# A change to a kernel

A Trainium2 kernel in raw Bass. Each change is traced through the code before it is run; then its result is given, and at the end why.

## The inputs

From the reference program:

~~~python
kernel_name = 'mk_perceiver_d1_seqx_r4_4f2611'
~~~

The reference program's inputs, by name, type and shape:

~~~text
x: float32 [32, 64, 256]
ctx_1024: float32 [32, 1601, 256]
L0_xattn_W_Q: float32 [256, 256]
L0_xattn_b_Q: float32 [256]
L0_xattn_W_K: float32 [256, 256]
L0_xattn_b_K: float32 [256]
L0_xattn_W_V: float32 [256, 256]
L0_xattn_b_V: float32 [256]
L0_xattn_W_O: float32 [256, 256]
L0_xattn_b_O: float32 [256]
L0_attn_time_decay: float32 [256]
L0_attn_time_first: float32 [256]
L0_attn_time_shift: float32 [1, 1, 256]
L0_attn_Wk: float32 [256, 256]
L0_attn_Wv: float32 [256, 256]
L0_attn_Wr: float32 [256, 256]
L0_attn_Wck: float32 [1024, 256]
L0_attn_Wcv: float32 [256, 1024]
L0_attn_Wcr: float32 [256, 256]
L0_attn_ln1_w: float32 [256]
L0_attn_ln1_b: float32 [256]
L0_attn_ln2_w: float32 [256]
L0_attn_ln2_b: float32 [256]
L0_ffn_fast_b: float32 [16, 16]
L0_ffn_w_fc: float32 [1024, 256]
L0_ffn_w_proj: float32 [256, 1024]
L0_ffn_u: float32 [1024, 16]
L0_ffn_v: float32 [16, 256]
L0_ffn_gate: float32 []
~~~

## The kernel

This version passes the check below. Parts that the changes do not touch are left out, as marked.

~~~python
from contextlib import ExitStack
import concourse.bass as bass
from concourse import mybir
F32 = mybir.dt.float32
F16 = mybir.dt.float16
ALU = mybir.AluOpType
ACT = mybir.ActivationFunctionType
AX = mybir.AxisListType
P = 128
NB, TQ, D = 32, 64, 256
NKEY = 1601
NH, DK = 16, 16
# ... lines 13 to 20 left out
TOK = NB * TQ
NTT = TOK // P
EPS = 1e-5
# ... lines 24 to 35 left out
def key_side_order():
# ... lines 37 to 41 left out
    early, after = 4, 2
# ... lines 43 to 62 left out
    kind, _, j = NUMBERED[m % len(NUMBERED)]
# ... lines 64 to 68 left out
def in_slots():
# ... lines 70 to 72 left out
    done = 0.0
# ... lines 74 to 92 left out
        def sb(name, shape, dt=F32):
            return st.enter_context(nc.sbuf_tensor(name, shape, dt))
# ... lines 95 to 111 left out
def setup_block(nc, x, wq, bq, wk, bk, wv, bv, ident_in, half_in, q_rows,
                ident, ident16, half, halfq, ones, xN, wkh, wkl, wvh, wvl, bq_c, bk_c, bv_c):
    NQ = TOK // 512
    with ExitStack() as st:
        def sb(name, shape, dt):
            return st.enter_context(nc.sbuf_tensor(name, shape, dt))
# ... lines 118 to 123 left out
        mv = sb("mv", [P, NTT, 2], F32)
        power = sb("power", [P, NTT], F32)
        veps = sb("veps", [P, NTT], F32)
        rstd = sb("rstd", [P, NTT], F32)
# ... lines 128 to 136 left out
        stat, aggr, eps_in, rstd_in, normed = sem("stat"), sem("aggr"), sem("eps_in"), sem("rstd_in"), sem("normed")
# ... lines 138 to 237 left out
def attention_block(nc, ctx_in, q_rows, ident, ident16, half, ones, wkh, wkl, wvh, wvl, bk_c, bv_c, combT):
    with ExitStack() as st:
        def sb(name, shape, dt):
            return st.enter_context(nc.sbuf_tensor(name, shape, dt))
# ... lines 242 to 282 left out
        with nc.Block() as block:
# ... lines 284 to 326 left out
            def _(pool):
                def sums(b):
                    for t in range(1, KT):
# ... lines 330 to 337 left out
                        else:
                            pool.wait_ge(acc_done, b.total(KT - 1, t - 1))
                            pool.tensor_tensor(a, a, PR[p_buf(b, t)][0:r, :], ALU.add).then_inc(acc_done, 1)
# ... lines 341 to 349 left out
            def _(act):
# ... lines 351 to 357 left out
                def key_use(q, r, n):
# ... lines 359 to 369 left out
                    if kind == "K":
# ... lines 371 to 373 left out
                        act.activation(Kh[:, o, 512 * g:512 * g + GW[g]], bank[:, 0:GW[g]], ACT.Identity,
                                       bias=bk_c[:, o:o + 1]).then_inc(k_high, 1)
                    else:
# ... lines 377 to 381 left out
                        act.copy(V[q.par][0:r, 2 * u:2 * u + nt, :],
                                 bank[0:r, 0:D * nt].rearrange("p (t d) -> p t d", t=nt)).then_inc(out_ring["V"], 1)
                def step(b, q, r):
                    for t in range(KT):
# ... lines 386 to 390 left out
                        for j in (2 * t, 2 * t + 1):
                            act.wait_ge(scored, b.total(2 * KT, j + 1))
                            act.activation(PR[p_buf(b, t)][0:m, 512 * (j % 2):512 * (j % 2) + 512], sc[j % SC][0:m, :],
                                           ACT.Exp).then_inc(exped, 1)
# ... lines 395 to 416 left out
            def _(dve):
                def split(q, g):
                    w = slice(512 * g, 512 * g + GW[g])
                    dve.wait_ge(ctx_high, q.total(NG, g + 1))
                    dve.tensor_tensor(cTl[q.par][:, :, w], ctxT[q.par][:, :, w], cTh[q.par][:, :, w],
                                      ALU.subtract).then_inc(ctx_split, 1)
                def key_use(q, r, n):
# ... lines 424 to 427 left out
                    if kind == "K":
# ... lines 429 to 434 left out
                        dve.scalar_tensor_tensor(Kl[:, o, w], bank[:, 0:GW[g]], bk_c[:, o:o + 1], Kh[:, o, w],
                                                 ALU.add, ALU.subtract).then_inc(out_ring["K"], 1)
                    elif kind == "B":
                        p, g = a
                        dve.wait_ge(in_ring["B"], q.total(COUNT["B"], j + 1))
                        dve.tensor_reduce(mx[:, p, g:g + 1], bank[:, :], AX.X, ALU.max).then_inc(out_ring["B"], 1)
                    elif kind == "R":
                        h, = a
                        dve.wait_ge(in_ring["R"], q.total(COUNT["R"], j + 1))
                        dve.tensor_reduce(mx[:, 4 * h:4 * h + 4, NG - 1],
                                          bank[:, 0:4 * KLAST].rearrange("p (a k) -> p a k", a=4),
                                          AX.X, ALU.max).then_inc(out_ring["R"], 1)
                        if h == 1:
# ... lines 448 to 451 left out
                            dve.tensor_reduce(nmx[:, :], mx[:, :, :], AX.X, ALU.max, negate=True).then_inc(maxed, 1)
                            dve.wait_ge(maxed, q.total(3, 1))
                            dve.tensor_scalar(mparts[:, :, 0], nmx[:, :], MSC, None, ALU.mult).then_inc(maxed, 1)
                            dve.wait_ge(maxed, q.total(3, 2))
                            dve.scalar_tensor_tensor(mparts[:, :, 1], nmx[:, :], MSC, mparts[:, :, 0],
                                                     ALU.mult, ALU.subtract).then_inc(maxed, 1)
# ... lines 458 to 464 left out
                def finish(b):
# ... lines 466 to 468 left out
                    dve.tensor_scalar(s_sel[:], out_ps[:, 1, :, 0:TQ], half[:, 0:1], None, ALU.mult).then_inc(outed, 1)
                    dve.tensor_scalar(o_sel[:], out_ps[:, 0, :, 0:TQ], half[:, 0:1], None, ALU.mult).then_inc(outed, 1)
                    dve.wait_ge(outed, b.total(8, 1))
                    dve.scalar_tensor_tensor(s_all[:], out_ps[:, 1, :, TQ:P], half[:, 1:2], s_sel[:],
                                             ALU.mult, ALU.add).then_inc(outed, 1)
                    dve.wait_ge(outed, b.total(8, 2))
                    dve.scalar_tensor_tensor(o_all[:], out_ps[:, 0, :, TQ:P], half[:, 1:2], o_sel[:],
                                             ALU.mult, ALU.add).then_inc(outed, 1)
                    dve.wait_ge(outed, b.total(8, 3))
                    dve.reciprocal(s_inv[:], s_all[:]).then_inc(outed, 1)
                    dve.wait_ge(outed, b.total(8, 5))
                    dve.tensor_tensor(o_nrm[:], o_all[:], s_inv[:], ALU.mult).then_inc(outed, 1)
                    dve.wait_ge(outed, b.total(8, 6))
                    for c in range(NC):
                        dve.tensor_scalar(combT[:, c, bass.ds(b.n * TQ, TQ)], o_nrm[:, c, :], bv_c[:, c:c + 1],
                                          None, ALU.add).then_inc(outed, 1)
# ... lines 485 to 511 left out
            def _(pe):
                def key_use(q, r, n):
# ... lines 514 to 535 left out
                    elif kind == "V":
                        u, = a
                        ch, cl = cTh[q.par], cTl[q.par]
                        for i in range(2):
# ... lines 540 to 544 left out
                            for c in range(NC):
                                for ct, wt in ((ch, wvh), (ch, wvl), (cl, wvh)):
                                    last = pe.matmul(bank[0:r, D * i:D * i + D], ct[:, c, w], wt[:, c, :],
                                                     start=(c == 0 and ct is ch and wt is wvh),
                                                     stop=(c == NC - 1 and ct is cl))
# ... lines 550 to 602 left out
                def step(prev, b, q, r):
                    for t in range(KT):
                        scores(b, t)
                        uses = SLOTS[t] if q is not None else []
                        first = (len(uses) + 1) // 2
                        for n in uses[:first]:
                            key_use(q, r, n)
                        if t == 0 and prev is not None:
# ... lines 611 to 613 left out
                        for n in uses[first:]:
                            key_use(q, r, n)
                    products(b, KT - 1)
                    if q is not None:
# ... lines 618 to 629 left out
                with pe.Fori(0, (NB - 4) // 2) as k:
# ... lines 631 to 636 left out
GTOK = 256
NS = 2
NGT = TOK // GTOK // NS
GTT = GTOK // P
GB = GTOK // TQ
HID = 1024
NHC = HID // P
NHP = NHC // 2
TRING = 4
TUSES = ([("O", 0), ("Z1", 0), ("X", 0), ("X", 1), ("X", 2), ("Y", 0), ("Z2", 0), ("CR", 0)]
         + [("CK", i) for i in range(NHP)] + [("CV", 0), ("Z3", 0)]
         + [("FC", i) for i in range(NHP)] + [("FP", 0)])
TKINDS = ["O", "Z1", "X", "Y", "Z2", "CR", "CK", "CV", "Z3", "FC", "FP"]
# ... lines 650 to 655 left out
def tail_block(nc, w, out, ident, xN, combT):
    with ExitStack() as st:
        def sb(name, shape, dt=F32):
            return st.enter_context(nc.sbuf_tensor(name, shape, dt))
        def both(name, shape):
            return [sb(f"{name}_{s}", shape) for s in range(NS)]
        def sem(name):
            return st.enter_context(nc.semaphore(name))
        def sems(name):
            return [sem(f"{name}_{s}") for s in range(NS)]
        wo = sb("wo", [P, NC, D])
        wkvr = sb("wkvr", [P, 3, NC, D])
        wcr = sb("wcr", [P, NC, D])
        wck = sb("wck", [P, NC, HID])
        wcv = sb("wcv", [P, NHC, D])
        wfc = sb("wfc", [P, NC, HID])
        wfp = sb("wfp", [P, NHC, D])
        bo_row = sb("bo_row", [P, D])
        cols = sb("cols", [P, 6, NC])
        low_u = sb("low_u", [16, HID])
        low_v = sb("low_v", [16, D])
        fast = sb("fast", [16, 16])
        gate = sb("gate", [16, 1])
        mix = sb("mix", [16, HID])
        ps = [st.enter_context(nc.psum_tensor(f"tps{i}", [P, 512], F32)) for i in range(NS * TRING)]
        weights_in = sem("weights_in")
        weight_block(nc, w, ident, ps, weights_in, wo, wkvr, wcr, wck, wcv, wfc, wfp, bo_row, cols,
# ... lines 683 to 692 stand in the diff
        rw = lT
        rl = [[aT[s], sT[s]] for s in range(NS)]
        cr, crs, cri = ([a[s][:, :, :] for s in range(NS)] for a in (eT, mT, pT))
        bb = both("bb", [P, NC, GTOK])
        nT = both("nT", [P, NC, GTOK])
        low = sb("low", [P, NC, GTOK])
        dd = both("dd", [P, 2, NC, GTOK])
        ee = both("ee", [P, 2, NC, GTOK])
        hid = both("hid", [P, NHC, GTOK])
# ... lines 702 to 713 stand in the diff
            return a[:, :].rearrange("p (n d) -> p n d", n=2)
        def flat(a):
# ... lines 716 to 727 stand in the diff
            def _(sp):
                def store(s, g):
                    sp.wait_ge(free[s]["FP"], g + 1)
                    sp.dma_start(out[bass.ds((NS * g + s) * GTT, GTT), :, :].rearrange("n p d -> p n d"),
                                 res[s][:]).then_inc(stored[s], 16)
                store(0, 0)
                with sp.Fori(1, NGT) as g:
                    store(1, g - 1)
                    store(0, g)
                store(1, NGT - 1)
                for s in range(NS):
                    sp.wait_ge(stored[s], 16 * NGT + 16)
            @block.gpsimd
            def _(pool):
# ... lines 742 to 784 stand in the diff
                    act.wait_ge(full[s][kind], TCOUNT[kind] * g + j + 1)
                    return bank(s, kind, j)
                def affine(s, g, kind, k):
                    b = take(s, g, kind)
                    for c in range(NC):
# ... lines 790 to 797 stand in the diff
                    act.wait_ge(wkv[s], NWKV * g + after)
                    act.activation(ee[s][:], dd[s][:], ACT.Exp).then_inc(exps[s], 1)
# ... lines 800 to 853 stand in the diff
                    dve.wait_ge(ln_stat[s], (NLN * g + k + 1) * GTT)
                    even, odd = stats[s][:, :, 1:3], stats[s][:, :, 4:6]
                    dve.tensor_tensor(m[:, 0, :], even[:, :, 0], odd[:, :, 0], ALU.add).then_inc(ln_aggr[s], 1)
                    dve.tensor_tensor(m[:, 1, :], even[:, :, 0], odd[:, :, 0], ALU.subtract).then_inc(ln_aggr[s], 1)
                    dve.tensor_tensor(m[:, 2, :], even[:, :, 1], odd[:, :, 1], ALU.add).then_inc(ln_aggr[s], 1)
                    dve.wait_ge(ln_aggr[s], (NLN * g + k) * NAG + 3)
                    dve.tensor_scalar(m[:, 3, :], m[:, 0, :], 0.5, None, ALU.mult).then_inc(ln_aggr[s], 1)
                    dve.tensor_tensor(m[:, 4, :], m[:, 1, :], m[:, 1, :], ALU.mult).then_inc(ln_aggr[s], 1)
                    dve.wait_ge(ln_aggr[s], (NLN * g + k) * NAG + 5)
# ... lines 863 to 885 stand in the diff
                def time_mix(s, g):
                    d, h = steps(dT[s]), steps(hT[s])
                    dve.wait_ge(free[s]["Z1"], NC * g + NC)
                    dve.tensor_tensor(d[:, :, 1:TQ], h[:, :, 1:TQ], h[:, :, 0:TQ - 1], ALU.subtract).then_inc(shifted[s], 1)
                    for c in range(NC):
# ... lines 891 to 904 stand in the diff
                    da, db, t = steps(dd[s][:, 0, :, :]), dd[s][:, 1, :, :], steps(top[s])
                    dve.wait_ge(free[s]["X"], 3 * g + 1)
                    dve.tensor_tensor_scan(flat(top[s]), flat(low), flat(kT[s]), 0.0, ALU.min, ALU.max).then_inc(wkv[s], 1)
                    did(s, g, 1)
                    dve.tensor_tensor(da[:, :, 1:TQ], t[:, :, 0:TQ - 1], t[:, :, 1:TQ], ALU.subtract).then_inc(wkv[s], 1)
                    dve.tensor_scalar(da[:, :, 0:1], t[:, :, 0:1], -1.0, None, ALU.mult).then_inc(wkv[s], 1)
                    dve.tensor_tensor(db, kT[s][:], top[s][:], ALU.subtract).then_inc(wkv[s], 1)
                def sum_scan(s, g):
                    ea, eb = ee[s][:, 0, :, :], ee[s][:, 1, :, :]
                    dve.wait_ge(exps[s], NEXP * g + 1)
                    dve.tensor_tensor(steps(eb)[:, :, 0:1], steps(eb)[:, :, 0:1], steps(ea)[:, :, 0:1],
                                      ALU.add).then_inc(wkv[s], 1)
                    did(s, g, 5)
                    dve.memset(steps(ea)[:, :, 0:1], 0.0).then_inc(wkv[s], 1)
                    did(s, g, 6)
                    dve.tensor_tensor_scan(flat(sT[s]), flat(ea), flat(eb), 0.0, ALU.mult, ALU.add).then_inc(wkv[s], 1)
                def log_before(s, g):
                    da, db = dd[s][:, 0, :, :], dd[s][:, 1, :, :]
                    dve.wait_ge(exps[s], NEXP * g + 2)
                    dve.tensor_tensor(steps(bb[s])[:, :, 1:TQ], steps(top[s])[:, :, 0:TQ - 1],
                                      steps(lT[s])[:, :, 0:TQ - 1], ALU.add).then_inc(wkv[s], 1)
                    did(s, g, 8)
                    dve.tensor_tensor(pT[s][:], bb[s][:], kT[s][:], ALU.max).then_inc(wkv[s], 1)
                    did(s, g, 9)
                    dve.tensor_tensor(da, bb[s][:], pT[s][:], ALU.subtract).then_inc(wkv[s], 1)
                    dve.tensor_tensor(db, kT[s][:], pT[s][:], ALU.subtract).then_inc(wkv[s], 1)
                def value_scan(s, g):
# ... lines 932 to 937 stand in the diff
                    dve.tensor_tensor_scan(flat(aT[s]), flat(ea), flat(mT[s]), 0.0, ALU.mult, ALU.add).then_inc(wkv[s], 1)
                    for c in range(NC):
                        dve.scalar_tensor_tensor(pT[s][:, c, :], kT[s][:, c, :], cols[:, 5, c:c + 1], bb[s][:, c, :],
                                                 ALU.add, ALU.max).then_inc(wkv[s], 1)
                    did(s, g, 16)
                    dve.tensor_tensor(da, bb[s][:], pT[s][:], ALU.subtract).then_inc(wkv[s], 1)
                    for c in range(NC):
                        dve.scalar_tensor_tensor(db[:, c, :], kT[s][:, c, :], cols[:, 5, c:c + 1], pT[s][:, c, :],
                                                 ALU.add, ALU.subtract).then_inc(wkv[s], 1)
                def quotient(s, g):
                    ea, eb = ee[s][:, 0, :, :], ee[s][:, 1, :, :]
                    dve.wait_ge(exps[s], NEXP * g + 4)
                    dve.tensor_tensor(steps(nT[s])[:, :, 1:TQ], steps(ea)[:, :, 1:TQ], steps(aT[s])[:, :, 0:TQ - 1],
                                      ALU.mult).then_inc(wkv[s], 1)
                    dve.tensor_tensor(mT[s][:], eb, vT[s][:], ALU.mult).then_inc(wkv[s], 1)
                    dve.tensor_tensor(sT[s][:], ea, eb, ALU.add).then_inc(wkv[s], 1)
# ... lines 954 to 1016 stand in the diff
                    before = tail_before(kind, j)
                    if before:
                        k, m = before
# ... lines 1020 to 1039 stand in the diff
                    for i in range(2):
                        for c in range(NC):
# ... lines 1042 to 1056 stand in the diff
                            last = pe.transpose(b[:, D * n + P * c:D * n + P * c + P], rw[s][:, c, P * n:P * n + P], ident[:])
                    last.then_inc(full[s]["Y"], 1)
                def channel_keys(s, g):
                    pe.wait_ge(mixed[s], 4 * g + 4)
                    by_tokens(s, g, "CR", xT[s], wcr, NC)
                    for i in range(NHP):
                        by_channels(s, g, "CK", i, wck, 2 * i, xT[s])
                def channel_values(s, g):
                    pe.wait_ge(squared[s], 2 * NHP * g + NHP)
                    by_tokens(s, g, "CV", hid[s], wcv, NHC)
                def feed_in(s, g):
# ... lines 1068 to 1100 stand in the diff
    with ExitStack() as st:
        def sem(name):
            return st.enter_context(nc.semaphore(name))
        def sb(name, shape):
            return st.enter_context(nc.sbuf_tensor(name, shape, F32))
        shapes = [(NHC, D), (NC, HID)]
        nat = [sb(f"nat{m}", [P, r, n]) for m, (r, n) in enumerate(shapes)]
        u1 = [sb(f"u1{m}", [P, r, n]) for m, (r, n) in enumerate(shapes)]
        u2 = [sb(f"u2{m}", [P, r, n]) for m, (r, n) in enumerate(shapes)]
        mean = [sb(f"mean{m}", [P, r]) for m, (r, n) in enumerate(shapes)]
        scale = [sb(f"scale{m}", [P, r]) for m, (r, n) in enumerate(shapes)]
        inv = [sb(f"inv{m}", [P, r]) for m, (r, n) in enumerate(shapes)]
        nat_in, low_in, terned, turned, kept, low_ps, low_kept, biased = (
            sem("nat_in"), sem("low_in"), sem("terned"), sem("w_turned"), sem("w_kept"), sem("low_ps"),
            sem("low_kept"), sem("biased"))
        with nc.Block() as block:
            @block.sync
            def _(sp):
                sp.dma_start(nat[0][:], w["w_fc"].rearrange("(r p) n -> p r n", p=P)).then_inc(nat_in, 16)
                sp.dma_start(nat[1][:], w["w_proj"].rearrange("(r p) n -> p r n", p=P)).then_inc(nat_in, 16)
                for dst, name in ((low_u, "u_T"), (low_v, "v"), (fast, "fast_b"), (gate, "gate"), (bo_row, "b_o")):
                    sp.dma_start(dst[:], w[name]).then_inc(low_in, 16)
                sp.dma_start(wo[:], w["w_o"].rearrange("(c p) n -> p c n", p=P)).then_inc(weights_in, 16)
                for m, name in enumerate(("wk_T", "wv_T", "wr_T")):
                    sp.dma_start(wkvr[:, m, :, :], w[name].rearrange("(c p) n -> p c n", p=P)).then_inc(weights_in, 16)
# ... lines 1126 to 1131 left out
            def _(pool):
                pool.wait_ge(low_in, 16 * 5)
                for n in range(NTT):
                    pool.tensor_tensor(xN[:, n, :], xN[:, n, :], bo_row[:], ALU.add).then_inc(biased, 1)
            @block.vector
            def _(dve):
                dve.wait_ge(nat_in, 32)
                done = 0
                for m, (r, n) in enumerate(shapes):
                    dve.tensor_reduce(mean[m][:], nat[m][:], AX.X, ALU.add, apply_absolute_value=True).then_inc(terned, 1)
                    dve.wait_ge(terned, done + 1)
                    dve.tensor_scalar(scale[m][:], mean[m][:], 1.0 / n, 1e-5, ALU.mult, ALU.max).then_inc(terned, 1)
                    dve.wait_ge(terned, done + 2)
                    dve.reciprocal(inv[m][:], scale[m][:]).then_inc(terned, 1)
                    dve.wait_ge(terned, done + 3)
                    for i in range(r):
                        dve.tensor_scalar(u1[m][:, i, :], nat[m][:, i, :], inv[m][:, i:i + 1], -1.0,
                                          ALU.mult, ALU.max).then_inc(terned, 1)
                    dve.wait_ge(terned, done + 3 + r)
                    dve.tensor_scalar(u2[m][:], u1[m][:], 1.0, MAGIC, ALU.min, ALU.add).then_inc(terned, 1)
                    dve.wait_ge(terned, done + 4 + r)
                    dve.scalar_tensor_tensor(u1[m][:], u2[m][:], MAGIC, nat[m][:], ALU.subtract,
                                             ALU.subtract).then_inc(terned, 1)
                    dve.wait_ge(terned, done + 5 + r)
                    dve.tensor_tensor(u2[m][:], u1[m][:], nat[m][:], ALU.add).then_inc(terned, 1)
                    dve.wait_ge(terned, done + 6 + r)
                    for i in range(r):
                        dve.tensor_scalar(u1[m][:, i, :], u2[m][:, i, :], scale[m][:, i:i + 1], None,
                                          ALU.mult).then_inc(terned, 1)
                    done += 6 + 2 * r
                dve.wait_ge(low_in, 16 * 5)
                for i in range(2):
                    dve.wait_ge(low_ps, i + 1)
                    dve.tensor_scalar(mix[:, 512 * i:512 * i + 512], ps[i][0:16, :], gate[:, 0:1], None,
                                      ALU.mult).then_inc(low_kept, 1)
                for b in range(4):
# ... lines 1168 to 1170 left out
                    dve.tensor_tensor(wfc[:, k, 512 * i:512 * i + 512], ps[b][:, :],
                                      wfc[:, k, 512 * i:512 * i + 512], ALU.add).then_inc(low_kept, 1)
            @block.scalar
            def _(act):
# ... lines 1175 to 1178 left out
                for b in range(4):
                    act.wait_ge(turned, 4 + b + 1)
                    act.copy(wfp[:, 2 * b:2 * b + 2, :],
                             ps[4 + b][:, :].rearrange("p (h d) -> p h d", h=2)).then_inc(kept, 1)
            @block.tensor
            def _(pe):
# ... lines 1185 to 1193 left out
                pe.wait_ge(terned, 6 + 2 * NHC)
# ... lines 1195 to 1199 left out
                pe.wait_ge(terned, 12 + 2 * NHC + 2 * NC)
                for b in range(4):
                    pe.wait_ge(kept, b + 1)
                    for h in range(2):
                        for o in range(NC):
                            last = pe.transpose(ps[4 + b][:, D * h + P * o:D * h + P * o + P],
                                                u1[1][:, o, P * (2 * b + h):P * (2 * b + h) + P], ident[:])
                    last.then_inc(turned, 1)
def kernel(**inputs):
# ... lines 1209 to 1217 left out
    first = (_np.arange(P) % 32 < DK).astype(_np.float32)
    data = {
# ... lines 1220 to 1222 left out
        "half": _np.stack([first, 1 - first], axis=1),
        "w_q": a["L0_xattn_W_Q"], "w_k": a["L0_xattn_W_K"], "w_v": a["L0_xattn_W_V"], "w_o": a["L0_xattn_W_O"],
        "b_q": columns(a["L0_xattn_b_Q"]), "b_k": columns(a["L0_xattn_b_K"]), "b_v": columns(a["L0_xattn_b_V"]),
        "b_o": _np.ascontiguousarray(_np.broadcast_to(a["L0_xattn_b_O"], (P, D))),
        "wk_T": turned("L0_attn_Wk"), "wv_T": turned("L0_attn_Wv"), "wr_T": turned("L0_attn_Wr"),
        "wcr_T": turned("L0_attn_Wcr"), "wck_T": turned("L0_attn_Wck"), "wcv_T": turned("L0_attn_Wcv"),
        "cols": _np.ascontiguousarray(_np.stack(
            [columns(a["L0_attn_" + n].reshape(D)) for n in
# ... lines 1231 to 1238 left out
    out = nc.dram_tensor("out_dram", (NTT, P, D), F32, kind="ExternalOutput").ap()
# ... lines 1240 to 1242 left out
~~~

## The check

Each version is built for the chip and then run in the instruction-level simulator with its race detector on. The run must end, and the outputs must be finite and agree with the reference within bounds. A version can fail by a data race, a semaphore race, a deadlock, NaN or inf, wrong values, a read of memory that it has not written, or a refusal by the build. The simulator fills memory that was never written with NaN and refuses most reads of bytes that still belong to an earlier tile.

## Change 1, to the kernel above

~~~diff
--- before.py
+++ after.py
@@ -683,10 +683,13 @@
                      low_u, low_v, fast, gate, mix, xN)
         x1, y, z, y2, xy, x2, res = (both(n, [P, GTT, D]) for n in ("x1", "y", "z", "y2", "xy", "x2", "res"))
         stats = both("tstats", [P, GTT, 6])
-        mv = both("tmv", [P, 6, GTT])
+        mv = both("tmv", [P, 7, GTT])
         veps = both("tveps", [P, GTT])
         rstd = both("trstd", [P, GTT])
+        rn = both("rn", [P, 4, GTT])
         power = sb("tpower", [P, GTT])
+        eps_t = sb("eps_t", [P, GTT])
+        one = sb("one", [P, 1])
         hT, dT, xT, kT, vT, eT = (both(n, [P, NC, GTOK]) for n in ("hT", "dT", "xT", "kT", "vT", "eT"))
         top, sT, lT, pT, aT, mT = (both(n, [P, NC, GTOK]) for n in ("top", "sT", "lT", "pT", "aT", "mT"))
         cb = kT
@@ -702,12 +705,12 @@
         full = [{k: sem(f"full_{k}_{s}") for k in TKINDS} for s in range(NS)]
         free = [{k: sem(f"free_{k}_{s}") for k in TKINDS} for s in range(NS)]
         preset = sem("preset")
-        cb_in = sems("cb_in")
+        cb_in, y_out, again, bb_zero = sems("cb_in"), sems("y_out"), sems("again"), sems("bb_zero")
         ln_stat, ln_aggr, ln_eps, ln_rstd, ln_out = (
             sems(n) for n in ("ln_stat", "ln_aggr", "ln_eps", "ln_rstd", "ln_out"))
         shifted, mixed, wkv, exps, squared, summed, stored, gated = (
             sems(n) for n in ("shifted", "mixed", "wkv", "exps", "squared", "xy_in", "stored", "gated"))
-        NLN, NWKV, NEXP, NAG = 4, 26, 4, 6
+        NLN, NWKV, NEXP, NAG = 3, 25, 6, 6
         def bank(s, kind, j=0):
             return ps[TRING * s + tail_bank(kind, j)]
         def in_two(a):
@@ -716,12 +719,16 @@
             return a[:, :, :].rearrange("p c k -> p (c k)")
         def steps(a):
             return a[:, :, :].rearrange("p c (b t) -> p (c b) t", t=TQ)
-        def both_streams(eng, first, second, pair):
+        def both_streams(eng, entry, first, second, pair):
+            entry(0, 0)
             first(0, 0)
-            pair(1, 0, 0, 0)
-            with eng.Fori(1, NGT) as g:
-                pair(0, g, 1, g - 1)
-                pair(1, g, 0, g)
+            entry(1, 0)
+            pair(1, 0, 0, 0, True)
+            with eng.Fori(1, NGT - 1) as g:
+                pair(0, g, 1, g - 1, True)
+                pair(1, g, 0, g, True)
+            pair(0, NGT - 1, 1, NGT - 2, True)
+            pair(1, NGT - 1, 0, NGT - 1, False)
             second(1, NGT - 1)
         with nc.Block() as block:
             @block.sync
@@ -742,43 +749,44 @@
                 def root(s, g, k):
                     pool.wait_ge(ln_eps[s], NLN * g + k + 1)
                     pool.tensor_tensor(rstd[s][:], veps[s][:], power[:], ALU.pow).then_inc(ln_rstd[s], 1)
-                def square(s, g, r, i):
-                    pool.wait_ge(free[s]["FC" if r else "CK"], NHP * g + i + 1)
-                    pool.tensor_tensor(hid[s][:, 2 * i:2 * i + 2, :], rl[s][i % 2][:], rl[s][i % 2][:],
-                                       ALU.mult).then_inc(squared[s], 1)
+                def root_again(s, g):
+                    r = rn[s]
+                    base = 4 * g
+                    pool.wait_ge(ln_rstd[s], NLN * g + 1)
+                    pool.tensor_tensor(r[:, 0, :], mv[s][:, 6, :], rstd[s][:], ALU.mult).then_inc(again[s], 1)
+                    pool.wait_ge(again[s], base + 1)
+                    pool.tensor_tensor(r[:, 1, :], r[:, 0, :], rstd[s][:], ALU.mult).then_inc(again[s], 1)
+                    pool.wait_ge(again[s], base + 2)
+                    pool.tensor_tensor(r[:, 2, :], r[:, 1, :], eps_t[:], ALU.add).then_inc(again[s], 1)
+                    pool.wait_ge(again[s], base + 3)
+                    pool.tensor_tensor(r[:, 3, :], r[:, 2, :], power[:], ALU.pow).then_inc(again[s], 1)
                 def residuals(s, g):
+                    pool.wait_ge(free[s]["Y"], g + 1)
                     pool.tensor_tensor(xy[s][:], x1[s][:], y2[s][:], ALU.add).then_inc(summed[s], 1)
+                def entry(s, g):
+                    root(s, g, 0)
+                    root_again(s, g)
                 def first(s, g):
-                    for k in range(3):
-                        root(s, g, k)
+                    root(s, g, 1)
                     residuals(s, g)
                 def second(s, g):
-                    for i in range(NHP):
-                        square(s, g, 0, i)
-                    root(s, g, 3)
-                    for i in range(NHP):
-                        square(s, g, 1, i)
-                def pair(x, gx, y, gy):
-                    square(y, gy, 0, 0)
-                    root(x, gx, 0)
-                    square(y, gy, 0, 1)
-                    root(x, gx, 1)
-                    square(y, gy, 0, 2)
-                    square(y, gy, 0, 3)
-                    root(y, gy, 3)
-                    for i in range(NHP):
-                        square(y, gy, 1, i)
-                    root(x, gx, 2)
-                    residuals(x, gx)
+                    root(s, g, 2)
+                def pair(x, gx, y, gy, more):
+                    root(y, gy, 2)
+                    if more:
+                        entry(y, gy + 1)
+                    first(x, gx)
                 for s in range(NS):
                     pool.memset(res[s][:], 0.0).then_inc(stored[s], 16)
                     pool.memset(bb[s][:], 0.0).then_inc(preset, 1)
                     pool.memset(nT[s][:], 0.0).then_inc(preset, 1)
                 pool.memset(power[:], -0.5).then_inc(preset, 1)
+                pool.memset(eps_t[:], EPS).then_inc(preset, 1)
+                pool.memset(one[:], 1.0).then_inc(preset, 1)
                 pool.memset(low[:], 3.0e38).then_inc(preset, 1)
-                pool.wait_ge(preset, 6)
+                pool.wait_ge(preset, 8)
                 pool.memset(steps(low)[:, :, 0:1], 0.0).then_inc(preset, 1)
-                both_streams(pool, first, second, pair)
+                both_streams(pool, entry, first, second, pair)
             @block.scalar
             def _(act):
                 def take(s, g, kind, j=0):
@@ -790,8 +798,9 @@
                         ins = act.activation(hT[s][:, c, :], in_two(b)[:, c, :], ACT.Identity,
                                              bias=cols[:, k + 1, c:c + 1], scale=cols[:, k, c:c + 1])
                         ins.then_inc(free[s][kind], 1)
-                def kvr(s, g):
+                def keys(s, g):
                     act.copy(kT[s][:], in_two(take(s, g, "X", 0))).then_inc(free[s]["X"], 1)
+                def values(s, g):
                     act.copy(vT[s][:], in_two(take(s, g, "X", 1))).then_inc(free[s]["X"], 1)
                     act.activation(eT[s][:], in_two(take(s, g, "X", 2)), ACT.Exp, scale=-1.0).then_inc(free[s]["X"], 1)
                 def exp_pair(s, g, after):
@@ -800,54 +809,74 @@
                 def log(s, g):
                     act.wait_ge(wkv[s], NWKV * g + 7)
                     act.activation(lT[s][:], sT[s][:], ACT.Ln).then_inc(exps[s], 1)
+                def inverse(s, g):
+                    act.wait_ge(wkv[s], NWKV * g + 24)
+                    act.activation(sT[s][:], pT[s][:], ACT.Ln).then_inc(exps[s], 1)
+                    act.wait_ge(exps[s], NEXP * g + 5)
+                    act.activation(bb[s][:], sT[s][:], ACT.Exp, scale=-1.0).then_inc(exps[s], 1)
                 def receptance(s, g):
                     act.activation(cr[s], in_two(take(s, g, "CR")), ACT.Exp, scale=-1.0).then_inc(free[s]["CR"], 1)
-                def relu(s, g, r, i):
+                    act.wait_ge(free[s]["CR"], g + 1)
+                    act.activation(crs[s], cr[s], ACT.Ln, bias=one[:, 0:1]).then_inc(gated[s], 1)
+                    act.wait_ge(gated[s], 3 * g + 1)
+                    act.activation(cri[s], crs[s], ACT.Exp, scale=-1.0).then_inc(gated[s], 1)
+                def hidden(s, g, r, i):
                     kind = "FC" if r else "CK"
                     b = take(s, g, kind, i)
-                    n = r * NHP + i
-                    if n >= 2:
-                        act.wait_ge(squared[s], 2 * NHP * g + n - 1)
+                    if r or i >= 2:
+                        act.wait_ge(squared[s], 2 * NHP * g + r * NHP + i - 1)
                     act.activation(rl[s][i % 2][:], in_two(b), ACT.Relu).then_inc(free[s][kind], 1)
+                    act.wait_ge(free[s][kind], NHP * g + i + 1)
+                    act.activation(hid[s][:, 2 * i:2 * i + 2, :], rl[s][i % 2][:], ACT.Square).then_inc(squared[s], 1)
                 def plain(s, g):
                     act.copy(hT[s][:], in_two(take(s, g, "Z3"))).then_inc(free[s]["Z3"], 1)
+                def entry(s, g):
+                    pass
                 def first(s, g):
                     affine(s, g, "Z1", 0)
-                    kvr(s, g)
+                    keys(s, g)
                     exp_pair(s, g, 4)
                     log(s, g)
                     exp_pair(s, g, 11)
+                    values(s, g)
                     exp_pair(s, g, 19)
+                    inverse(s, g)
                     affine(s, g, "Z2", 2)
                 def second(s, g):
+                    hidden(s, g, 0, 0)
                     receptance(s, g)
-                    for i in range(NHP):
-                        relu(s, g, 0, i)
+                    for i in range(1, NHP):
+                        hidden(s, g, 0, i)
                     plain(s, g)
                     for i in range(NHP):
-                        relu(s, g, 1, i)
-                def pair(x, gx, y, gy):
+                        hidden(s, g, 1, i)
+                def pair(x, gx, y, gy, more):
+                    affine(x, gx, "Z1", 0)
+                    hidden(y, gy, 0, 0)
                     receptance(y, gy)
-                    for i in range(NHP):
-                        relu(y, gy, 0, i)
-                    affine(x, gx, "Z1", 0)
-                    kvr(x, gx)
+                    for i in range(1, NHP):
+                        hidden(y, gy, 0, i)
+                    keys(x, gx)
                     exp_pair(x, gx, 4)
                     log(x, gx)
+                    values(x, gx)
                     exp_pair(x, gx, 11)
                     plain(y, gy)
-                    relu(y, gy, 1, 0)
+                    hidden(y, gy, 1, 0)
                     exp_pair(x, gx, 19)
-                    for i in range(1, NHP):
-                        relu(y, gy, 1, i)
+                    hidden(y, gy, 1, 1)
+                    hidden(y, gy, 1, 2)
+                    inverse(x, gx)
+                    hidden(y, gy, 1, 3)
                     affine(x, gx, "Z2", 2)
-                both_streams(act, first, second, pair)
+                act.wait_ge(preset, 9)
+                both_streams(act, entry, first, second, pair)
             @block.vector
             def _(dve):
                 def take(s, g, kind, j=0):
                     dve.wait_ge(full[s][kind], TCOUNT[kind] * g + j + 1)
                     return bank(s, kind, j)
-                def norm(s, g, k, src, dst):
+                def deviation(s, g, k, src):
                     m = mv[s]
                     for n in range(GTT):
                         dve.bn_stats(stats[s][:, n, :], src[:, n, :]).then_inc(ln_stat[s], 1)
@@ -863,23 +892,31 @@
                     dve.scalar_tensor_tensor(m[:, 5, :], m[:, 4, :], D / 4.0, m[:, 2, :],
                                              ALU.mult, ALU.add).then_inc(ln_aggr[s], 1)
                     dve.wait_ge(ln_aggr[s], (NLN * g + k) * NAG + 6)
+                    if k == 0:
+                        dve.tensor_scalar(m[:, 6, :], m[:, 5, :], 1.0 / D, None, ALU.mult).then_inc(y_out[s], 1)
                     dve.tensor_scalar(veps[s][:], m[:, 5, :], 1.0 / D, EPS, ALU.mult, ALU.add).then_inc(ln_eps[s], 1)
+                def scaled(s, g, k, src, dst, done):
                     dve.wait_ge(ln_rstd[s], NLN * g + k + 1)
                     for n in range(GTT):
-                        dve.tensor_scalar(dst[:, n, :], src[:, n, :], m[:, 3, n:n + 1], rstd[s][:, n:n + 1],
-                                          ALU.subtract, ALU.mult).then_inc(ln_out[s], 1)
-                def normed(s, g, k):
-                    dve.wait_ge(ln_out[s], (NLN * g + k + 1) * GTT)
+                        dve.tensor_scalar(dst[:, n, :], src[:, n, :], mv[s][:, 3, n:n + 1], rstd[s][:, n:n + 1],
+                                          ALU.subtract, ALU.mult).then_inc(done, 1)
                 def fetch(s, g):
                     dve.tensor_copy(cb[s][:], combT[:, :, bass.ds((NS * g + s) * GTOK, GTOK)]).then_inc(cb_in[s], 1)
                 def enter(s, g):
                     dve.tensor_tensor(x1[s][:], in_two(take(s, g, "O")), xN[:, bass.ds((NS * g + s) * GTT, GTT), :],
                                       ALU.add).then_inc(free[s]["O"], 1)
                     dve.wait_ge(free[s]["O"], g + 1)
-                    norm(s, g, 0, x1[s], y[s])
-                    normed(s, g, 0)
-                    norm(s, g, 1, y[s], z[s])
-                def mixing(s, g, k):
+                    deviation(s, g, 0, x1[s])
+                def enter_end(s, g, after):
+                    scaled(s, g, 0, x1[s], y[s], y_out[s])
+                    dve.wait_ge(y_out[s], 3 * g + 3)
+                    if after:
+                        dve.wait_ge(full[s]["Z3"], g)
+                    dve.wait_ge(again[s], 4 * g + 4)
+                    for n in range(GTT):
+                        dve.tensor_scalar(z[s][:, n, :], y[s][:, n, :], rn[s][:, 3, n:n + 1], None,
+                                          ALU.mult).then_inc(ln_out[s], 1)
+                def mixing(s):
                     for c in range(NC):
                         dve.scalar_tensor_tensor(xT[s][:, c, :], dT[s][:, c, :], cols[:, 4, c:c + 1], hT[s][:, c, :],
                                                  ALU.mult, ALU.add).then_inc(mixed[s], 1)
@@ -891,14 +928,14 @@
                         dve.tensor_scalar(d[:, GB * c:GB * c + GB, 0:1], h[:, GB * c:GB * c + GB, 0:1],
                                           cols[:, 4, c:c + 1], None, ALU.subtract).then_inc(shifted[s], 1)
                     dve.wait_ge(shifted[s], 5 * g + 3)
-                    mixing(s, g, 0)
+                    mixing(s)
                 def channel_mix(s, g):
                     d, h = steps(dT[s]), steps(hT[s])
                     dve.wait_ge(free[s]["Z2"], NC * g + NC)
                     dve.tensor_tensor(d[:, :, 1:TQ], h[:, :, 0:TQ - 1], h[:, :, 1:TQ], ALU.subtract).then_inc(shifted[s], 1)
                     dve.tensor_tensor(d[:, :, 0:1], h[:, :, TQ - 1:TQ], h[:, :, 0:1], ALU.subtract).then_inc(shifted[s], 1)
                     dve.wait_ge(shifted[s], 5 * g + 5)
-                    mixing(s, g, 1)
+                    mixing(s)
                 def did(s, g, j):
                     dve.wait_ge(wkv[s], NWKV * g + j)
                 def running_max(s, g):
@@ -932,6 +969,7 @@
                     da, db = dd[s][:, 0, :, :], dd[s][:, 1, :, :]
                     ea, eb = ee[s][:, 0, :, :], ee[s][:, 1, :, :]
                     dve.wait_ge(exps[s], NEXP * g + 3)
+                    dve.wait_ge(free[s]["X"], 3 * g + 2)
                     dve.tensor_tensor(mT[s][:], eb, vT[s][:], ALU.mult).then_inc(wkv[s], 1)
                     dve.memset(steps(ea)[:, :, 0:1], 0.0).then_inc(wkv[s], 1)
                     did(s, g, 13)
@@ -954,63 +992,74 @@
                     did(s, g, 21)
                     dve.tensor_tensor(aT[s][:], nT[s][:], mT[s][:], ALU.add).then_inc(wkv[s], 1)
                     did(s, g, 22)
+                    dve.wait_ge(free[s]["X"], 3 * g + 3)
                     dve.scalar_tensor_tensor(pT[s][:], eT[s][:], 1.0, sT[s][:], ALU.add, ALU.mult).then_inc(wkv[s], 1)
-                    did(s, g, 24)
-                    dve.reciprocal(sT[s][:], pT[s][:]).then_inc(wkv[s], 1)
+                def quotient_end(s, g):
+                    dve.wait_ge(exps[s], NEXP * g + 6)
+                    dve.tensor_tensor(rw[s][:], aT[s][:], bb[s][:], ALU.mult).then_inc(wkv[s], 1)
                     did(s, g, 25)
-                    dve.tensor_tensor(rw[s][:], aT[s][:], sT[s][:], ALU.mult).then_inc(wkv[s], 1)
+                    dve.memset(steps(bb[s])[:, :, 0:1], 0.0).then_inc(bb_zero[s], 1)
                 def middle(s, g):
                     dve.tensor_tensor(y2[s][:], in_two(take(s, g, "Y")), y[s][:], ALU.add).then_inc(free[s]["Y"], 1)
                     dve.wait_ge(free[s]["Y"], g + 1)
-                    norm(s, g, 2, y2[s], z[s])
-                def receptance(s, g):
-                    dve.wait_ge(free[s]["CR"], g + 1)
-                    dve.tensor_scalar(crs[s], cr[s], 1.0, None, ALU.add).then_inc(gated[s], 1)
-                    dve.wait_ge(gated[s], 3 * g + 1)
-                    dve.reciprocal(cri[s], crs[s]).then_inc(gated[s], 1)
+                    deviation(s, g, 1, y2[s])
+                def middle_end(s, g):
+                    scaled(s, g, 1, y2[s], z[s], ln_out[s])
                 def channel_out(s, g):
                     dve.wait_ge(gated[s], 3 * g + 2)
-                    dve.tensor_tensor(crs[s], in_two(take(s, g, "CV")), cri[s], ALU.mult).then_inc(free[s]["CV"], 1)
+                    dve.tensor_tensor(cr[s], in_two(take(s, g, "CV")), cri[s], ALU.mult).then_inc(free[s]["CV"], 1)
                     dve.wait_ge(free[s]["CV"], g + 1)
                     dve.wait_ge(summed[s], g + 1)
-                    dve.tensor_tensor(x2[s][:], crs[s], xy[s][:], ALU.add).then_inc(gated[s], 1)
+                    dve.tensor_tensor(x2[s][:], cr[s], xy[s][:], ALU.add).then_inc(gated[s], 1)
                     dve.wait_ge(gated[s], 3 * g + 3)
-                    norm(s, g, 3, x2[s], z[s])
+                    deviation(s, g, 2, x2[s])
+                def channel_end(s, g):
+                    scaled(s, g, 2, x2[s], z[s], ln_out[s])
                 def leave(s, g):
                     b = take(s, g, "FP")
                     dve.wait_ge(stored[s], 16 * g + 16)
                     dve.tensor_tensor(res[s][:], in_two(b), x2[s][:], ALU.add).then_inc(free[s]["FP"], 1)
-                def first(s, g):
+                def entry(s, g, after=False):
                     fetch(s, g)
                     enter(s, g)
+                    enter_end(s, g, after)
+                def first(s, g):
                     time_mix(s, g)
                     running_max(s, g)
                     sum_scan(s, g)
                     log_before(s, g)
                     value_scan(s, g)
                     quotient(s, g)
+                    quotient_end(s, g)
                     middle(s, g)
+                    middle_end(s, g)
                 def second(s, g):
                     channel_mix(s, g)
-                    receptance(s, g)
                     channel_out(s, g)
+                    channel_end(s, g)
                     leave(s, g)
-                def pair(x, gx, y, gy):
-                    fetch(x, gx)
+                def pair(x, gx, y, gy, more):
                     channel_mix(y, gy)
-                    enter(x, gx)
-                    receptance(y, gy)
                     time_mix(x, gx)
                     running_max(x, gx)
                     sum_scan(x, gx)
                     log_before(x, gx)
                     channel_out(y, gy)
+                    channel_end(y, gy)
                     value_scan(x, gx)
+                    if more:
+                        fetch(y, gy + 1)
                     quotient(x, gx)
+                    if more:
+                        enter(y, gy + 1)
+                    quotient_end(x, gx)
+                    if more:
+                        enter_end(y, gy + 1, True)
+                    middle(x, gx)
                     leave(y, gy)
-                    middle(x, gx)
-                dve.wait_ge(preset, 7)
-                both_streams(dve, first, second, pair)
+                    middle_end(x, gx)
+                dve.wait_ge(preset, 9)
+                both_streams(dve, entry, first, second, pair)
             @block.tensor
             def _(pe):
                 def give(s, g, kind, j=0):
@@ -1020,20 +1069,22 @@
                         reads = NC if k in ("Z1", "Z2") else 1
                         pe.wait_ge(free[s][k], TCOUNT[k] * reads * g + (m + 1) * reads)
                     return bank(s, kind, j)
-                def turn(s, g, kind, k):
-                    pe.wait_ge(ln_out[s], (NLN * g + k + 1) * GTT)
+                def turn(s, g, kind, norms):
+                    pe.wait_ge(ln_out[s], norms * GTT)
                     b = give(s, g, kind)
                     for c in range(NC):
                         for n in range(GTT):
                             last = pe.transpose(b[:, GTOK * c + P * n:GTOK * c + P * n + P],
                                                 z[s][:, n, P * c:P * c + P], ident[:])
                     last.then_inc(full[s][kind], 1)
-                def by_tokens(s, g, kind, src, wt, n_in):
+                def by_tokens(s, g, kind, src, wt, n_in, between=None):
                     b = give(s, g, kind)
                     for n in range(GTT):
                         for c in range(n_in):
                             last = pe.matmul(b[:, D * n:D * n + D], src[:, c, P * n:P * n + P], wt[:, c, :],
                                              start=(c == 0), stop=(c == n_in - 1))
+                        if n == 0 and between is not None:
+                            between()
                     last.then_inc(full[s][kind], 1)
                 def by_channels(s, g, kind, j, wt, o, src):
                     b = give(s, g, kind, j)
@@ -1042,15 +1093,19 @@
                             last = pe.matmul(b[:, GTOK * i:GTOK * i + GTOK], wt[:, c, P * (o + i):P * (o + i) + P],
                                              src[:, c, :], start=(c == 0), stop=(c == NC - 1))
                     last.then_inc(full[s][kind], 1)
-                def project(s, g):
+                def project(s, g, after=False):
                     pe.wait_ge(cb_in[s], g + 1)
+                    if after:
+                        pe.wait_ge(free[s]["FC"], NHP * g)
                     by_tokens(s, g, "O", cb[s], wo, NC)
-                def kvr(s, g):
+                def keys(s, g):
                     pe.wait_ge(mixed[s], 4 * g + 2)
-                    for m in range(3):
+                    by_channels(s, g, "X", 0, wkvr[:, 0, :, :], 0, xT[s])
+                def values(s, g):
+                    for m in (1, 2):
                         by_channels(s, g, "X", m, wkvr[:, m, :, :], 0, xT[s])
                 def turn_back(s, g):
-                    pe.wait_ge(wkv[s], NWKV * g + 26)
+                    pe.wait_ge(wkv[s], NWKV * g + 25)
                     b = give(s, g, "Y")
                     for n in range(GTT):
                         for c in range(NC):
@@ -1068,33 +1123,36 @@
                     pe.wait_ge(free[s]["Z3"], g + 1)
                     for i in range(NHP):
                         by_channels(s, g, "FC", i, wfc, 2 * i, hT[s])
-                def feed_out(s, g):
+                def feed_out(s, g, between=None):
                     pe.wait_ge(squared[s], 2 * NHP * g + 2 * NHP)
-                    by_tokens(s, g, "FP", hid[s], wfp, NHC)
+                    by_tokens(s, g, "FP", hid[s], wfp, NHC, between)
+                def entry(s, g):
+                    project(s, g)
                 def first(s, g):
-                    project(s, g)
-                    turn(s, g, "Z1", 1)
-                    kvr(s, g)
+                    turn(s, g, "Z1", NLN * g + 1)
+                    keys(s, g)
+                    values(s, g)
                     turn_back(s, g)
-                    turn(s, g, "Z2", 2)
+                    turn(s, g, "Z2", NLN * g + 2)
                 def second(s, g):
                     channel_keys(s, g)
                     channel_values(s, g)
-                    turn(s, g, "Z3", 3)
+                    turn(s, g, "Z3", NLN * g + 3)
                     feed_in(s, g)
                     feed_out(s, g)
-                def pair(x, gx, y, gy):
-                    project(x, gx)
+                def pair(x, gx, y, gy, more):
+                    turn(x, gx, "Z1", NLN * gx + 1)
                     channel_keys(y, gy)
-                    turn(x, gx, "Z1", 1)
-                    kvr(x, gx)
+                    keys(x, gx)
                     channel_values(y, gy)
-                    turn(y, gy, "Z3", 3)
+                    values(x, gx)
+                    turn(y, gy, "Z3", NLN * gy + 3)
                     feed_in(y, gy)
-                    feed_out(y, gy)
-                    turn_back(x, gx)
-                    turn(x, gx, "Z2", 2)
-                both_streams(pe, first, second, pair)
+                    if more:
+                        project(y, gy + 1, True)
+                    feed_out(y, gy, lambda: turn_back(x, gx))
+                    turn(x, gx, "Z2", NLN * gx + 2)
+                both_streams(pe, entry, first, second, pair)
 def weight_block(nc, w, ident, ps, weights_in, wo, wkvr, wcr, wck, wcv, wfc, wfp, bo_row, cols,
                  low_u, low_v, fast, gate, mix, xN):
     MAGIC = 1.5 * 2.0 ** 23
~~~

### Trace

1. Hunks in diff order.
- Buffers: `mv` grows to 7 rows; `rn`, `eps_t`, `one` are new.
- Semaphores: `y_out`, `again`, `bb_zero` are new; `NLN, NWKV, NEXP, NAG = 3, 25, 6, 6`.
- `both_streams` gains `entry` and peels its last two pairs.
- GpSimd: `square` leaves, `root_again` arrives, `preset` waits move to 8 and 9.
- ScalarE: `keys`/`values` split, `inverse`, Ln/Exp receptance, `hidden` with Square.
- VectorE: `norm` splits into `deviation`/`scaled`; z becomes `y * rn[:, 3]`; the reciprocals leave; `bb` column 0 is rezeroed.
- TensorE: `turn` takes a count, `project(after)` moves up, `feed_out` runs `turn_back` between its halves.

2. Loop coverage. TOK = 2048, so NGT = 4 and `Fori(1, 3)` gives g = 1, 2. Entries are (0,0), (1,0), then pair(1,0,0,0) enters (0,1), pair(0,1,1,0) enters (1,1), and so on to (1,2) and (0,3). The peeled pair(0,3,1,2) enters (1,3); pair(1,3,0,3,False) enters nothing; `second(1,3)` closes. Each stream gets four of each part, in order.

3. Are the norm counters right? ln_out gains two in `enter_end`, `middle_end` and `channel_end`, six per g; `turn` waits 2(3g+1), 2(3g+2), 2(3g+3). For g = 2 that is 14, 16, 18. `y_out` gains one in `deviation` k=0 and two in `scaled`, and its wait is 3g+3. `again` gains four per g and waits 4g+4. Counts agree.

4. wkv: running_max 1–4, sum_scan 5–7, log_before 8–11, value_scan 12–19 (NC = 2), quotient nT 20, mT 21, sT 22, aT 23, pT 24, rw 25. `inverse` waits 24 and `turn_back` 25. exps: 1, Ln 2, 3, 4, `inverse` 5 and 6; the waits match. gated: ScalarE adds two, VectorE the third after waiting 3g+2; ScalarE's next add needs CR of g+1, which needs VectorE's later `channel_mix`. No increment floats.

5. Does GpSimd read `mv[:, 6]` without a wait on `y_out`? Its chain is `ln_eps`, incremented by the VectorE instruction directly after the row-6 write, then `ln_rstd`. The Trainium skill's PSUM page states that VectorE, ScalarE and GpSimd queues are strict FIFO. FIFO issue alone is not data visibility, so the old code is consulted as evidence: its `value_scan` read `vT` after only `exps`, a later ScalarE increment, while `vT` was counted on `free["X"]`. The checker accepted a later completion on the producing engine. Row 6 is covered in the same manner; its next write follows the `again` wait.

6. Who initialises the new names? preset: bb twice, nT twice, power, eps_t, one, low make 8; the low slice makes 9. GpSimd waits 8 before using `eps_t`; ScalarE and VectorE wait 9. `one` is therefore written before `bias=one[:, 0:1]`. All three are SBUF fp32, legal there. The [P,4,2] `rn` rows are each written before use, with a wait between.

7. Is `bb` safe as inverse output? ScalarE overwrites it after wkv 24, beyond the last reads at 15–17. VectorE multiplies after exps 6, waits 25, then clears column 0. Nothing waits on `bb_zero`, but the reader is VectorE's own next `log_before`; `middle` follows with a wait on its own `free["Y"]`, a later VectorE completion. `sT` is overwritten by Ln only after step 24 has read it.

8. Buffer reuse across the earlier entry. `fetch(y, gy+1)` writes kT[y], whose WKV phase ended in the previous pair. x1[y] is overwritten by `enter` after `channel_out` waited `summed`. z[y] was read by Z3; `enter_end` waits `full["Z3"] >= gy+1`. y[y] was last read by `middle`. cr=eT is overwritten after gated 3g+2, beyond Ln's read. hid is rewritten for r=1 only after FC is full, issued after CV on TensorE; the PE page states matmuls complete in program order.

9. rl alternation: hidden n = 4 waits squared 3, the third square, which freed aT. r=0, i=0,1 have no such wait, but `rw` read aT before Y and Z2.

10. PSUM. `tail_bank` is left out; with use index modulo TRING, as TUSES suggests, O lies in bank 0 after FC2, Z1 in bank 1 after FC3, X0 in bank 2 after FP. `project` waits all FC freed, `NHP * g`, which covers O, Z1 and X1 under any mapping onto FC banks. X0 waits mixed, from `time_mix` after `leave` on VectorE. O of gy+1 now precedes FP of gy, whose bank differs from O's. `turn_back` uses the other stream's banks, and FP's first half has stopped by then.

11. Deadlock, middle pair. TensorE does Z1(x), CR/CK(y), X0(x), CV(y), X1/X2(x), Z3(y), FC(y), O(y+1), half FP, Y(x), half FP, Z2(x).
- CK3 needs CR freed: ScalarE runs `hidden(0,0)` then `receptance`, needing only CK0 and CR, already full.
- `values(x)` follows CV, which needs squares 1–4, issued earlier on ScalarE.
- `plain(y)` needs Z3, from `channel_end`, which VectorE runs before `value_scan`.
- VectorE's `enter(y+1)` needs O, which needs `hidden(1,3)`, which follows `inverse(x)`, which needs wkv 24 from `quotient(x)`, placed before `enter`.
- `quotient_end` follows and meets exps 6; Y then passes; `middle(x)` precedes `leave(y)`, and FP's second half needs nothing more.
- GpSimd: root(y,2), root(y,0), again, root(x,1), residuals(x); VectorE feeds the roots in that order, and `free["Y"]` for residuals just before the last.
No cycle is left.

12. At the start, ScalarE `first` places `values` after exp 11. `value_scan` waits exps 3 and then `free["X"] >= 3g+2`; quotient waits 3g+3 before eT. Closed.

13. Values. var(y) = var·rstd², so `rn` = (var·rstd² + EPS)^-0.5, with the mean of y near zero; this equals the second norm. exp(-ln(p)) replaces 1/p with p positive: (1+e^-r) times a sum near or above 1. exp(-ln(1+e^-r)) is the sigmoid. ScalarE tables err slightly, by tens of ULP.

14. Forecast: no fault survives. The riskiest new access is ScalarE's write to `bb` with its rezeroing; `act.wait_ge(wkv[s], NWKV * g + 24)` and `did(s, g, 25)` close it. What remains uncertain is the left-out bank mapping and the checker's view of row 6.

Verdict before the run: it passes the check (chance of passing: 84 in 100).

### Result

The version passed the check.

## Why change 1 passed

A near version failed with a data race:

~~~text
RaceCondition: Single-core race (core 0)
READ(vT_0) without proper synchronization with prior op WRITE(vT_0) which is Activation instruction #1471, but this READ is only synchronized with Activation instructions through #1470.
Prior Instruction I-6649 : ACT TensorCopy wait:S[full_X_0]>=2 out=[dt.float32@vT_0_set:[[512, 128], [1, 512]]] in=[dt.float32@tps3_set:[[512, 128], [1, 512]]]  update:S[free_X_0]++1
Current Instruction I-7199 : DVE TensorTensor wait:S[exps_0]>=3 out=[dt.float32@mT_0_set:[[512, 128], [1, 512]]] in=[dt.float32@ee_0_set+512:[[1024, 128], [1, 512]], dt.float32@vT_0_set:[[512, 128], [1, 512]]] op=AluOpType.mult  update:S[wkv_0]++1
~~~

From that version to this one:

~~~diff
--- before.py
+++ after.py
@@ -844,7 +844,8 @@
                     affine(s, g, "Z2", 2)
                 def second(s, g):
-                    for i in range(NHP):
+                    hidden(s, g, 0, 0)
+                    receptance(s, g)
+                    for i in range(1, NHP):
                         hidden(s, g, 0, i)
-                    receptance(s, g)
                     plain(s, g)
                     for i in range(NHP):
@@ -852,8 +853,9 @@
                 def pair(x, gx, y, gy, more):
                     affine(x, gx, "Z1", 0)
-                    for i in range(NHP):
+                    hidden(y, gy, 0, 0)
+                    receptance(y, gy)
+                    for i in range(1, NHP):
                         hidden(y, gy, 0, i)
                     keys(x, gx)
-                    receptance(y, gy)
                     exp_pair(x, gx, 4)
                     log(x, gx)
@@ -968,4 +970,5 @@
                     ea, eb = ee[s][:, 0, :, :], ee[s][:, 1, :, :]
                     dve.wait_ge(exps[s], NEXP * g + 3)
+                    dve.wait_ge(free[s]["X"], 3 * g + 2)
                     dve.tensor_tensor(mT[s][:], eb, vT[s][:], ALU.mult).then_inc(wkv[s], 1)
                     dve.memset(steps(ea)[:, :, 0:1], 0.0).then_inc(wkv[s], 1)
@@ -990,4 +993,5 @@
                     dve.tensor_tensor(aT[s][:], nT[s][:], mT[s][:], ALU.add).then_inc(wkv[s], 1)
                     did(s, g, 22)
+                    dve.wait_ge(free[s]["X"], 3 * g + 3)
                     dve.scalar_tensor_tensor(pT[s][:], eT[s][:], 1.0, sT[s][:], ALU.add, ALU.mult).then_inc(wkv[s], 1)
                 def quotient_end(s, g):
~~~

The place most easily broken is the first use of `vT`. In ScalarE's `first`, `exp_pair(s, g, 11)` now comes before `values(s, g)`, so the third `exps` increment is issued before the copy into `vT`. `value_scan` waits for `exps` 3 and then reads `vT`. At g = 0 that count is met with the copy still pending.

The near version's message shows this. The DVE TensorTensor carries only `wait:S[exps_0]>=3` and is synchronized through Activation instruction #1470. The write of `vT_0` is #1471, and it signals `free_X_0`. The added `dve.wait_ge(free[s]["X"], 3 * g + 2)` closes it. That semaphore rises by one each for kT, vT and eT, so at g = 0 the value 2 means that the vT copy has completed.

In the earlier kernel `kvr` made all three X evacuations before any `exp_pair`, so `exps` 3 came from a later ScalarE instruction. In `pair`, `values(x, gx)` still precedes `exp_pair(x, gx, 11)`. Only the peeled `first` exposes the read.

The deciding rule comes from the message: a read must be synchronized at least through its writer on the producing engine. The order of the lines comes from the code.

On a chip. No chip run of this version is shown, and a pass in the simulator leaves that open.

The trace in hindsight. The forecast was right. Step 12 decided it: it saw `values` after exp 11 in `first` and found the wait for `3g+2`.

Step 1 is false in "GpSimd: ... `preset` waits move to 8 and 9": GpSimd waits 8, and the 9 is waited by VectorE and ScalarE, as step 6 says. Step 13 understates the peak error in "tens of ULP": the Trainium skill's page on activation LUTs measures exp at up to 165 ULP, with mean 25.

Step 10 rested on the left-out `tail_bank`. The message's `tps3` for the second X use fits its guess, and the pass settles the mapping for the checker. It also settles row 6 of `mv` and the reuse of `bb` there. Step 14 ranked `bb` above `vT`, the read that did break nearby.

To carry over. When a producer's instruction is moved past another whose semaphore a consumer already waits on, check in each peeled and looped order that the consumer's waits can be met only after the moved write has completed, for example by a count that only the moved write, or a later compute instruction on that engine, can reach.
